# DLRM tower: embedding lookups, pairwise feature products and a three-layer MLP

A Trainium2 kernel in raw Bass, and a series of changes to it. Each change is traced through the code, then its result is given.

The batch runs in halves of 256 samples, each made of two tiles of 128, with a prologue half, a loop and a final half written out after it. Rows of 19 tables are gathered by DMA and transposed on the tensor engine. The other 7 tables stay in SBUF as high and low parts, are looked up by one-hot matmuls, and pass through `stage`. Both kinds of feature go through the two `ps_feat` banks into `feat[0]` or `feat[1]`; `products` forms the pairwise products in `ps_gram`, which are copied to `z` and packed by DMA into `zp` for the MLP, which in the loop runs one half behind. Every engine has its own instruction stream, and counting semaphores such as `emptied`, `staged_used`, `z_copied` and `mlp_copied` order writers and readers.

## The inputs

The reference program's inputs, by name, type and shape:

~~~text
r_dense_x: float32 [2048, 128]
ids: int32 [2048, 26]
tbl_0: float32 [1250, 128]
tbl_1: float32 [125000, 128]
tbl_2: float32 [1000, 128]
tbl_3: float32 [1000, 128]
tbl_4: float32 [12500, 128]
tbl_5: float32 [1250, 128]
tbl_6: float32 [12500, 128]
tbl_7: float32 [12500, 128]
tbl_8: float32 [1250, 128]
tbl_9: float32 [1250, 128]
tbl_10: float32 [12500, 128]
tbl_11: float32 [12500, 128]
tbl_12: float32 [1250, 128]
tbl_13: float32 [12500, 128]
tbl_14: float32 [1000, 128]
tbl_15: float32 [1000, 128]
tbl_16: float32 [12500, 128]
tbl_17: float32 [1000, 128]
tbl_18: float32 [12500, 128]
tbl_19: float32 [1250, 128]
tbl_20: float32 [1250, 128]
tbl_21: float32 [1250, 128]
tbl_22: float32 [1000, 128]
tbl_23: float32 [1000, 128]
tbl_24: float32 [1250, 128]
tbl_25: float32 [1000, 128]
W_top1: float32 [479, 512]
b_top1: float32 [512]
W_top2: float32 [512, 256]
b_top2: float32 [256]
W_top3: float32 [256, 1]
~~~

## The kernel

This version passes the check below.

~~~python
from contextlib import ExitStack
import numpy as np
import concourse.bass as bass
from concourse import mybir
F32 = mybir.dt.float32
F32R = mybir.dt.float32r
I32 = mybir.dt.int32
ALU = mybir.AluOpType
ACT = mybir.ActivationFunctionType
P = 128
D = 128
TABLES = 26
F = TABLES + 1
FPAD = 32
HID1, HID2 = 512, 256
HALF = 2 * P
KEPT = 7
CHUNKS, VROWS = 8, 125
PAIRS = [range(n, min(n + 2, KEPT)) for n in range(0, KEPT, 2)]
GATHERED = TABLES - KEPT
GROUPS = [range(f, min(f + 4, GATHERED)) for f in range(0, GATHERED, 4)]
TURNS = len(GROUPS)
Z_COLS = [(1, 8), (9, 6), (15, 6), (21, 6)]
Z_WIDTH = 8
GROUP = 4
BATCH = 8
BATCHES = P // GROUP // BATCH
RECTS = [(0, 2, 3, 5), (0, 5, 3, 8), (1, 0, 3, 11), (1, 3, 3, 14), (2, 0, 3, 18), (2, 3, 3, 20),
         (3, 0, 3, 24), (3, 3, 3, 26), (0, 0, 2, 2)]
RECT_AT = [sum(r[3] for r in RECTS[:n]) for n in range(len(RECTS))]
ZP_CHUNKS = 4
HALF_USES = [("pair", 0), ("pair", 1), ("tile 0", 0), ("tile 0", 1), ("pair", 2), ("tile 0", 2),
             ("tile 0", 3), ("pair", 3), ("tile 0", 4)] + [("tile 1", n) for n in range(TURNS)]
MLP_OUTS = HID1 // P + HID2 // P + 1
def turn_use(r, n):
    return len(HALF_USES) * (r // 2) + HALF_USES.index((f"tile {r % 2}", n))
def pair_use(a, p):
    return len(HALF_USES) * a + HALF_USES.index(("pair", p))
def share(a, tile):
    return (a, slice(0, HALF)) if tile is None else (a + tile, slice(P * tile, P * (tile + 1)))
def bass_dlrm_tower(nc, dense_t, ids_gathered, ids_kept, gathered, kept, w1, b1, w2, b2, w3, out):
    B = ids_gathered.shape[0]
    LOOPS = B // P // 4
    with ExitStack() as ctx:
        def sb(name, shape, dt=F32):
            return ctx.enter_context(nc.sbuf_tensor(name, shape, dt))
        def pb(name, shape):
            return ctx.enter_context(nc.psum_tensor(name, shape, F32))
        def sem(name):
            return ctx.enter_context(nc.semaphore(name))
        ident = sb("ident", [P, P])
        nought, turnstile = sb("nought", [P, 1]), sb("turnstile", [P, 4])
        row_int, row_no = sb("row_int", [P, CHUNKS], I32), sb("row_no", [P, CHUNKS])
        table_hi = sb("table_hi", [VROWS, KEPT, CHUNKS, D], F32R)
        table_lo = sb("table_lo", [VROWS, KEPT, CHUNKS, D], F32R)
        ids_now = sb("ids_now", [P, 4, GATHERED], I32)
        rows = sb("rows", [P, 2, GATHERED, D])
        ids_row = sb("ids_row", [P, KEPT, HALF], I32)
        hot = sb("hot", [P, 2, CHUNKS, HALF], F32R)
        stage = sb("stage", [P, KEPT + 1, HALF])
        feat = [sb(f"feat{i}", [P, P, FPAD]) for i in range(2)]
        z = [sb(f"z{i}", [P, Z_WIDTH, HALF]) for i in range(2)]
        zp = sb("zp", [P, ZP_CHUNKS, HALF])
        zp_hi = sb("zp_hi", [P, ZP_CHUNKS, HALF], F32R)
        zp_lo = sb("zp_lo", [P, ZP_CHUNKS, HALF], F32R)
        w1_hi, w1_lo = (sb(f"w1_{x}", [P, ZP_CHUNKS, HID1], F32R) for x in ("hi", "lo"))
        w2_hi, w2_lo = (sb(f"w2_{x}", [P, HID1 // P, HID2], F32R) for x in ("hi", "lo"))
        w3_sb = sb("w3_sb", [P, HID2 // P])
        b1_sb = sb("b1_sb", [P, HID1 // P])
        b2_sb = sb("b2_sb", [P, HID2 // P])
        hid1 = sb("hid1", [P, HID1 // P, HALF])
        hid1_hi = sb("hid1_hi", [P, HID1 // P, HALF], F32R)
        hid1_lo = sb("hid1_lo", [P, HID1 // P, HALF], F32R)
        hid2 = sb("hid2", [P, HID2 // P, HALF])
        y = sb("y", [1, HALF])
        ps_feat = [pb(f"ps_feat{i}", [P, 512]) for i in range(2)]
        ps_gram = [pb(f"ps_gram{i}", [P, BATCH, P]) for i in range(2)]
        ps_mlp = [pb(f"ps_mlp{i}", [P, 512]) for i in range(2)]
        constants_set = sem("constants_set")
        ident_ready = sem("ident_ready")
        row_no_ready = sem("row_no_ready")
        pads_ready = sem("pads_ready")
        weights_landed = sem("weights_landed")
        table_landed = [sem(f"table_landed{n}") for n in range(KEPT)]
        hi_ready, lo_ready = sem("hi_ready"), sem("lo_ready")
        ids_landed = [sem(f"ids_landed{r}") for r in range(4)]
        rows_landed = [[sem(f"rows_landed{r}_{n}") for n in range(TURNS)] for r in range(4)]
        passed = sem("passed")
        ids_row_landed = sem("ids_row_landed")
        ids_last_landed = sem("ids_last_landed")
        dense_landed = sem("dense_landed")
        hot_built = sem("hot_built")
        hot_used = sem("hot_used")
        turned = sem("turned")
        emptied = [sem("emptied0"), sem("emptied1")]
        staged_used = sem("staged_used")
        gram_done = sem("gram_done")
        z_copied = [sem("z_copied0"), sem("z_copied1")]
        packed = [sem("packed0"), sem("packed1")]
        packed_last = sem("packed_last")
        weights_hi = sem("weights_hi")
        weights_split = sem("weights_split")
        zp_free = sem("zp_free")
        zp_hi_ready = sem("zp_hi_ready")
        hid1_hi_ready, hid1_lo_ready = sem("hid1_hi_ready"), sem("hid1_lo_ready")
        mlp_done = sem("mlp_done")
        mlp_copied = sem("mlp_copied")
        y_written = sem("y_written")
        y_free = sem("y_free")
        block = ctx.enter_context(nc.Block())
        PACK_IN = 16 * (len(RECTS) + 1)
        def lent(n):
            if n < 4:
                return z[n // 2][0:VROWS, 4 * (n % 2):4 * (n % 2 + 1), :].rearrange("p c d -> p (c d)")
            s = CHUNKS * D // FPAD
            return feat[1][0:VROWS, s * (n - 4):s * (n - 3), :].rearrange("p s f -> p (s f)")
        w1_lent = z[1][:].rearrange("p c d -> p (c d)")
        w2_lent = zp[:].rearrange("p c d -> p (c d)")
        @block.sync
        def _(sp):
            def load_ids(at, r):
                sp.dma_start(ids_now[:, r, :], ids_gathered[bass.ds(at, P), :]).then_inc(ids_landed[r], 16)
            def load_ids_row(at):
                sp.dma_start(ids_row[:, 0:KEPT - 1, :], ids_kept[0:KEPT - 1, bass.ds(at, HALF)].partition_broadcast(P)
                             ).then_inc(ids_row_landed, 16)
            def load_ids_last(at):
                sp.dma_start(ids_row[:, KEPT - 1:KEPT, :], ids_kept[KEPT - 1:KEPT, bass.ds(at, HALF)]
                             .partition_broadcast(P)).then_inc(ids_last_landed, 16)
            def load_dense(at):
                sp.dma_start(stage[:, KEPT, :], dense_t[:, bass.ds(at, HALF)]).then_inc(dense_landed, 16)
            def pack(i, a, tile=None):
                if tile != 1:
                    sp.wait_ge(zp_free, 2 * i + a + 1)
                    sp.dma_start(zp[:, ZP_CHUNKS - 1, :], dense_t[:, bass.ds((2 * i + a) * HALF, HALF)]
                                 ).then_inc(packed[a], 16)
                for e in range(2):
                    extra = 1 if e == 1 and tile == 1 else 0
                    sp.wait_ge(z_copied[e], BATCHES // 2 * (4 * i + 2 * a + (2 if tile is None else tile + 1)) + extra)
                cols = share(a, tile)[1]
                done = packed_last if tile == 1 else packed[a]
                for (q, c, width, height), at in zip(RECTS, RECT_AT):
                    sp.dma_start(zp[at:at + height, 0:width, cols],
                                 z[a][FPAD * q:FPAD * q + height, c:c + width, cols]).then_inc(done, 16)
            def load_table(n):
                sp.dma_start(lent(n), kept[n].rearrange("(p c) d -> p (c d)", c=CHUNKS)
                             ).then_inc(table_landed[n], 16)
            load_ids(0, 0)
            load_ids_row(0)
            for n in range(KEPT):
                load_table(n)
            load_ids_last(0)
            for r in range(1, 4):
                load_ids(r * P, r)
            load_dense(0)
            sp.dma_start(w2_lent.rearrange("p (k m) -> p k m", m=HID2), w2.rearrange("(k p) m -> p k m", p=P)
                         ).then_inc(weights_landed, 16)
            sp.dma_start(w3_sb[:], w3).then_inc(weights_landed, 16)
            sp.dma_start(b1_sb[:], b1).then_inc(weights_landed, 16)
            sp.dma_start(b2_sb[:], b2).then_inc(y_free, 16)
            sp.wait_ge(lo_ready, 4)
            sp.dma_start(w1_lent, w1.rearrange("p c m -> p (c m)")).then_inc(weights_landed, 16)
            sp.wait_ge(hot_built, KEPT - 1)
            load_ids_row(HALF)
            sp.wait_ge(hot_built, KEPT)
            load_ids_last(HALF)
            with sp.Fori(0, LOOPS - 1) as i:
                for a in range(2):
                    sp.wait_ge(staged_used, 2 * (2 * i + a + 1))
                    load_dense((2 * i + a + 1) * HALF)
                    for r in range(2 * a, 2 * a + 2):
                        sp.wait_ge(turned, TURNS * (4 * i + r + 1))
                        load_ids((4 * i + r + 4) * P, r)
                    sp.wait_ge(hot_built, KEPT * (2 * i + a + 2) - 1)
                    load_ids_row((2 * i + a + 2) * HALF)
                    pack(i, a)
                    sp.wait_ge(hot_built, KEPT * (2 * i + a + 2))
                    load_ids_last((2 * i + a + 2) * HALF)
            sp.wait_ge(staged_used, 2 * (2 * LOOPS - 1))
            load_dense((2 * LOOPS - 1) * HALF)
            pack(LOOPS - 1, 0)
            pack(LOOPS - 1, 1, 0)
            pack(LOOPS - 1, 1, 1)
        @block.gpsimd
        def _(pool):
            def gather(i, r):
                pool.wait_ge(ids_landed[r], 16 * (i + 1))
                nc.gpsimd.tensor_tensor(turnstile[:, r:r + 1], nought[:], nought[:], ALU.add).then_inc(passed, 1)
                for n, group in enumerate(GROUPS):
                    for f in group:
                        nc.gpsimd.indirect_dma_start(
                            rows[:, r % 2, f, :], None, gathered[f],
                            bass.IndirectOffsetOnAxis(ap=ids_now[:, r, f:f + 1], axis=0),
                        ).then_inc(rows_landed[r][n], 16)
            nc.gpsimd.iota(row_int[:], [[1, CHUNKS]], base=0, channel_multiplier=CHUNKS).then_inc(row_no_ready, 1)
            pool.wait_ge(constants_set, 2)
            nc.gpsimd.affine_select(out=ident[:], in_=ident[:], compare_op=ALU.not_equal, fill=1.0, base=0,
                                    pattern=[[-1, P]], channel_multiplier=1).then_inc(ident_ready, 1)
            for r in range(4):
                if r >= 2:
                    pool.wait_ge(turned, TURNS * (r - 1))
                gather(0, r)
            with pool.Fori(1, LOOPS) as i:
                for r in range(4):
                    pool.wait_ge(turned, TURNS * (4 * i + r - 1))
                    pool.wait_ge(passed, 4 * i + r)
                    gather(i, r)
        def emptied_before(use, i, bank):
            return len(HALF_USES) * i + (use - bank + 1) // 2
        @block.tensor
        def _(pe):
            def bank_free(use, i):
                if use >= 2 or not isinstance(i, int) or i > 0:
                    pe.wait_ge(emptied[use % 2], emptied_before(use, i, use % 2))
            def turn(i, r, ns):
                for n in ns:
                    use = turn_use(r, n)
                    pe.wait_ge(rows_landed[r % 4][n], 16 * len(GROUPS[n]) * (i + r // 4 + 1))
                    bank_free(use, i)
                    for k, f in enumerate(GROUPS[n]):
                        mm = nc.tensor.transpose(ps_feat[use % 2][:, k * P:(k + 1) * P],
                                                 rows[:, r % 2, f, :], ident[:])
                    mm.then_inc(turned, 1)
            def look_up(i, a, p):
                use = pair_use(a, p)
                bank_free(use, i)
                for k, n in enumerate(PAIRS[p]):
                    if isinstance(i, int) and a == 0:
                        pe.wait_ge(lo_ready, n + 1)
                    pe.wait_ge(hot_built, KEPT * (2 * i + a) + n + 1)
                    for c in range(CHUNKS):
                        for table in (table_hi, table_lo):
                            mm = nc.tensor.matmul(ps_feat[use % 2][:, k * HALF:(k + 1) * HALF],
                                                  table[:, n, c, :], hot[0:VROWS, (KEPT * a + n) % 2, c, :],
                                                  start=(c == 0 and table is table_hi),
                                                  stop=(c == CHUNKS - 1 and table is table_lo))
                    mm.then_inc(hot_used, 1)
            def products(i, r, ms):
                if isinstance(i, int) and r < 2:
                    pe.wait_ge(pads_ready, r + 1)
                if ms[0] == 0:
                    for e in range(2):
                        pe.wait_ge(emptied[e], emptied_before(turn_use(r, TURNS - 1) + 1, i, e))
                    pe.wait_ge(staged_used, 4 * i + r + 1)
                x = feat[r % 2]
                for m in ms:
                    b = BATCHES * r + m
                    if b >= 2 or not isinstance(i, int) or i > 0:
                        pe.wait_ge(z_copied[b % 2], BATCHES * 2 * i + b // 2)
                    for c in range(BATCH):
                        s = GROUP * (BATCH * m + c)
                        mm = nc.tensor.matmul(
                            ps_gram[b % 2][:, c, 0:GROUP * F],
                            x[:, s:s + GROUP, :].rearrange("d s f -> d (s f)"),
                            x[:, s:s + GROUP, 0:F], start=True, stop=True)
                    mm.then_inc(gram_done, 1)
            def split_matmuls(result, w_hi, w_lo, x_hi, x_lo, n):
                terms = [(w, x) for w, x in ((w_hi, x_hi), (w_hi, x_lo), (w_lo, x_hi))]
                chunks = ZP_CHUNKS
                for c in range(chunks):
                    for k, (w, x) in enumerate(terms):
                        mm = nc.tensor.matmul(result, w[:, c, n * P:(n + 1) * P], x[:, c, :],
                                              start=(c == 0 and k == 0), stop=(c == chunks - 1 and k == 2))
                mm.then_inc(mlp_done, 1)
            def layer1(i, a, ns, turns=1):
                if ns[0] == 0:
                    pe.wait_ge(zp_free, 2 * i + a + turns + 1)
                for n in ns:
                    if n >= 1:
                        pe.wait_ge(mlp_copied, MLP_OUTS * (2 * i + a) + n - 1)
                    split_matmuls(ps_mlp[(MLP_OUTS * a + n) % 2][:, 0:HALF], w1_hi, w1_lo, zp_hi, zp_lo, n)
            def layer2(i, a, ns, parts=1):
                if ns[0] == 0:
                    pe.wait_ge(hid1_lo_ready, 2 * i + a + parts)
                for n in ns:
                    if n >= 1:
                        pe.wait_ge(mlp_copied, MLP_OUTS * (2 * i + a) + HID1 // P + n - 1)
                    split_matmuls(ps_mlp[(MLP_OUTS * a + HID1 // P + n) % 2][:, 0:HALF], w2_hi, w2_lo,
                                  hid1_hi, hid1_lo, n)
            def layer3(i, a):
                u = MLP_OUTS * a + MLP_OUTS - 1
                pe.wait_ge(mlp_copied, MLP_OUTS * 2 * i + u)
                for c in range(HID2 // P):
                    mm = nc.tensor.matmul(ps_mlp[u % 2][0:1, 0:HALF], w3_sb[:, c:c + 1], hid2[:, c, :],
                                          start=(c == 0), stop=(c == HID2 // P - 1))
                mm.then_inc(mlp_done, 1)
            def half(i, a, before):
                turn(i, 2 * a, [0, 1])
                look_up(i, a, 2)
                turn(i, 2 * a, [2, 3])
                look_up(i, a, 3)
                turn(i, 2 * a, [4])
                products(i, 2 * a, [0, 1])
                if before:
                    layer1(i, a - 1, [0, 1])
                products(i, 2 * a, [2, 3])
                turn(i, 2 * a + 1, [0, 1])
                if before:
                    layer1(i, a - 1, [2])
                turn(i, 2 * a + 1, [2, 3])
                if before:
                    layer1(i, a - 1, [3])
                turn(i, 2 * a + 1, [4])
                look_up(i, a + 1, 0)
                products(i, 2 * a + 1, [0, 1])
                if before:
                    layer2(i, a - 1, [0, 1])
                look_up(i, a + 1, 1)
                if before:
                    layer3(i, a - 1)
                products(i, 2 * a + 1, [2, 3])
            pe.wait_ge(ident_ready, 1)
            look_up(0, 0, 0)
            look_up(0, 0, 1)
            half(0, 0, False)
            pe.wait_ge(weights_split, 2)
            pe.wait_ge(weights_landed, 16 * 4)
            with pe.Fori(0, LOOPS - 1) as i:
                half(i, 1, True)
                half(i, 2, True)
            last = LOOPS - 1
            turn(last, 2, [0, 1])
            look_up(last, 1, 2)
            turn(last, 2, [2, 3])
            look_up(last, 1, 3)
            turn(last, 2, [4])
            products(last, 2, range(BATCHES))
            turn(last, 3, range(TURNS))
            products(last, 3, range(BATCHES))
            layer1(last, 0, [0, 1, 2, 3])
            layer2(last, 0, [0, 1], parts=HID1 // P)
            layer3(last, 0)
            layer1(last, 1, [0, 1, 2, 3], turns=2)
            layer2(last, 1, [0, 1], parts=2 * HID1 // P - 1)
            layer3(last, 1)
        LAST_ACT, LAST_DVE = (2, 3), (0, 1)
        def copy_products(eng, copy, ms, i, r, js=range(GROUP)):
            for m in ms:
                b = BATCHES * r + m
                eng.wait_ge(gram_done, BATCHES * 4 * i + b + 1)
                s = P * (r % 2) + GROUP * BATCH * m
                for j in js:
                    for q, (g, width) in enumerate(Z_COLS):
                        at = F * j + g
                        last = copy(
                            z[r // 2 % 2][FPAD * q:FPAD * (q + 1), 0:width, s + j:s + GROUP * BATCH:GROUP],
                            ps_gram[b % 2][FPAD * j:FPAD * (j + 1), :, at:at + width].rearrange("p b c -> p c b"))
                last.then_inc(z_copied[b % 2], 1)
        def copy_turned(eng, copy, ns, i, r):
            for n in ns:
                use = turn_use(r, n)
                eng.wait_ge(turned, TURNS * (4 * i + r) + n + 1)
                copy(feat[r % 2][:, :, GROUPS[n].start:GROUPS[n].stop].rearrange("d s f -> d f s"),
                     ps_feat[use % 2][:, 0:P * len(GROUPS[n])].rearrange("d (f s) -> d f s", s=P)).then_inc(emptied[use % 2], 1)
        @block.scalar
        def _(act):
            copy = nc.scalar.copy
            def stage_pair(i, a, p):
                use = pair_use(a, p)
                act.wait_ge(hot_used, KEPT * (2 * i + a) + PAIRS[p].stop)
                if a >= 1:
                    act.wait_ge(staged_used, 2 * (2 * i + a))
                copy(stage[:, PAIRS[p].start:PAIRS[p].stop, :],
                     ps_feat[use % 2][:, 0:HALF * len(PAIRS[p])].rearrange("d (f s) -> d f s", s=HALF)
                     ).then_inc(emptied[use % 2], 1)
            def split_zp(i, a, tile=None):
                run, cols = share(a, tile)
                if tile == 1:
                    act.wait_ge(packed_last, PACK_IN - 16)
                else:
                    act.wait_ge(packed[a % 2], PACK_IN * (i + a // 2 + 1))
                copy(zp_hi[:, :, cols], zp[:, :, cols]).then_inc(zp_hi_ready, 1)
            def split_hid1(i, a, n=None):
                ns = slice(0, HID1 // P) if n is None else slice(n, n + 1)
                act.wait_ge(mlp_copied, MLP_OUTS * (2 * i + a) + ns.stop)
                copy(hid1_hi[:, ns, :], hid1[:, ns, :]).then_inc(hid1_hi_ready, 1)
            def results(i, a, layer, ns):
                hid, bias, first = [(hid1, b1_sb, 0), (hid2, b2_sb, HID1 // P)][layer - 1]
                for n in ns:
                    act.wait_ge(mlp_done, MLP_OUTS * (2 * i + a) + first + n + 1)
                    nc.scalar.activation(hid[:, n, :], ps_mlp[(MLP_OUTS * a + first + n) % 2][:, 0:HALF],
                                         ACT.Relu, bias=bias[:, n:n + 1]).then_inc(mlp_copied, 1)
            def store_y(i, a):
                act.wait_ge(mlp_done, MLP_OUTS * (2 * i + a + 1))
                act.wait_ge(y_free, 16 * (2 * i + a + 1))
                copy(y[:], ps_mlp[(MLP_OUTS * a + MLP_OUTS - 1) % 2][0:1, 0:HALF]).then_inc(mlp_copied, 1)
                act.wait_ge(mlp_copied, MLP_OUTS * (2 * i + a + 1))
                act.dma_start(out[bass.ds((2 * i + a) * HALF, HALF), :].rearrange("b o -> o b"), y[:]
                              ).then_inc(y_free, 16)
            def half(i, a, before):
                copy_turned(act, copy, [0, 1], i, 2 * a)
                stage_pair(i, a, 2)
                copy_turned(act, copy, [3], i, 2 * a)
                stage_pair(i, a, 3)
                copy_turned(act, copy, [4], i, 2 * a)
                if before:
                    split_zp(i, a - 1)
                else:
                    act.wait_ge(lo_ready, KEPT)
                copy_products(act, copy, [0], i, 2 * a)
                if not before:
                    act.wait_ge(weights_landed, 16 * 4)
                    copy(w1_hi[:].rearrange("p c m -> p (c m)"), w1_lent).then_inc(weights_hi, 1)
                    copy(w2_hi[:].rearrange("p c m -> p (c m)"), w2_lent).then_inc(weights_hi, 1)
                if before:
                    results(i, a - 1, 1, [0, 1])
                copy_products(act, copy, [2], i, 2 * a)
                copy_turned(act, copy, [0, 1], i, 2 * a + 1)
                if before:
                    results(i, a - 1, 1, [2])
                copy_turned(act, copy, [2, 3], i, 2 * a + 1)
                if before:
                    results(i, a - 1, 1, [3])
                    split_hid1(i, a - 1)
                copy_turned(act, copy, [4], i, 2 * a + 1)
                stage_pair(i, a + 1, 0)
                copy_products(act, copy, [0], i, 2 * a + 1)
                if before:
                    results(i, a - 1, 2, [0, 1])
                stage_pair(i, a + 1, 1)
                if before:
                    store_y(i, a - 1)
                copy_products(act, copy, [2], i, 2 * a + 1)
            for n in range(KEPT):
                act.wait_ge(table_landed[n], 16)
                copy(table_hi[:, n, :, :].rearrange("p c d -> p (c d)"), lent(n)).then_inc(hi_ready, 1)
            stage_pair(0, 0, 0)
            stage_pair(0, 0, 1)
            half(0, 0, False)
            act.wait_ge(weights_split, 2)
            with act.Fori(0, LOOPS - 1) as i:
                half(i, 1, True)
                half(i, 2, True)
            last = LOOPS - 1
            copy_turned(act, copy, [0, 1], last, 2)
            stage_pair(last, 1, 2)
            copy_turned(act, copy, [3], last, 2)
            stage_pair(last, 1, 3)
            copy_turned(act, copy, [4], last, 2)
            split_zp(last, 0)
            copy_products(act, copy, [0, 2], last, 2)
            copy_turned(act, copy, [0, 2, 4], last, 3)
            copy_products(act, copy, [0, 2], last, 3)
            copy_products(act, copy, [3], last, 3, LAST_ACT)
            for n in range(HID1 // P):
                results(last, 0, 1, [n])
                split_hid1(last, 0, n)
            split_zp(last, 1, 0)
            split_zp(last, 1, 1)
            results(last, 0, 2, [0, 1])
            store_y(last, 0)
            for n in range(HID1 // P):
                results(last, 1, 1, [n])
                split_hid1(last, 1, n)
            results(last, 1, 2, [0, 1])
            store_y(last, 1)
            act.wait_ge(y_free, 16 * (2 * LOOPS + 1))
        @block.vector
        def _(dve):
            copy = nc.vector.tensor_copy
            def build(i, a, ns):
                if ns[0] == 0:
                    dve.wait_ge(ids_row_landed, 16 * (2 * i + a + 1))
                for n in ns:
                    if n == KEPT - 1:
                        dve.wait_ge(ids_last_landed, 16 * (2 * i + a + 1))
                    if a > 0 or n >= 2:
                        dve.wait_ge(hot_used, KEPT * (2 * i + a) + n - 1)
                    for c in range(CHUNKS):
                        op = nc.vector.tensor_scalar(hot[0:VROWS, (KEPT * a + n) % 2, c, :],
                                                     ids_row[0:VROWS, n, :],
                                                     row_no[0:VROWS, c:c + 1], None, ALU.is_equal)
                    op.then_inc(hot_built, 1)
            def take_staged(i, r):
                h = r // 2
                for e in range(2):
                    dve.wait_ge(emptied[e], emptied_before(pair_use(h, len(PAIRS) - 1) + 1, i, e))
                dve.wait_ge(dense_landed, 16 * (2 * i + h + 1))
                copy(feat[r % 2][:, :, GATHERED:F].rearrange("d s f -> d f s"),
                     stage[:, :, P * (r % 2):P * (r % 2) + P]).then_inc(staged_used, 1)
            def rest(lo, x, hi, cols=slice(None)):
                return nc.vector.tensor_tensor(lo[:, :, cols], x, hi[:, :, cols].bitcast(F32), ALU.subtract)
            def rest_zp(i, a, tile=None):
                run, cols = share(a, tile)
                dve.wait_ge(zp_hi_ready, 2 * i + run + 1)
                rest(zp_lo, zp[:, :, cols], zp_hi, cols).then_inc(zp_free, 1)
            def rest_hid1(i, a, n=None):
                ns = slice(0, HID1 // P) if n is None else slice(n, n + 1)
                before = (HID1 // P - 1) * a if n is not None else 0
                dve.wait_ge(hid1_hi_ready, 2 * i + a + 1 + before + ns.start)
                rest(hid1_lo[:, ns, :], hid1[:, ns, :], hid1_hi[:, ns, :]).then_inc(hid1_lo_ready, 1)
            def half(i, a, before):
                build(i, a, [6])
                copy_turned(dve, copy, [2], i, 2 * a)
                take_staged(i, 2 * a)
                if not before:
                    dve.wait_ge(lo_ready, KEPT)
                    nc.vector.memset(feat[1][:, :, F:FPAD], 0.0).then_inc(pads_ready, 1)
                take_staged(i, 2 * a + 1)
                if before:
                    rest_zp(i, a - 1)
                copy_products(dve, copy, [1], i, 2 * a)
                build(i, a + 1, [0, 1])
                copy_products(dve, copy, [3], i, 2 * a)
                if before:
                    rest_hid1(i, a - 1)
                else:
                    dve.wait_ge(weights_hi, 2)
                    rest(w1_lo, w1_lent.rearrange("p (c m) -> p c m", m=HID1), w1_hi).then_inc(weights_split, 1)
                    rest(w2_lo, w2_lent.rearrange("p (c m) -> p c m", m=HID2), w2_hi).then_inc(weights_split, 1)
                    dve.wait_ge(weights_split, 2)
                    nc.vector.memset(zp[P - 32:P, 2, :], 0.0).then_inc(zp_free, 1)
                build(i, a + 1, [2, 3])
                copy_products(dve, copy, [1], i, 2 * a + 1)
                build(i, a + 1, [4, 5])
                copy_products(dve, copy, [3], i, 2 * a + 1)
            nc.vector.memset(ident[:], 0.0).then_inc(constants_set, 1)
            nc.vector.memset(nought[:], 0.0).then_inc(constants_set, 1)
            nc.vector.memset(feat[0][:, :, F:FPAD], 0.0).then_inc(pads_ready, 1)
            dve.wait_ge(row_no_ready, 1)
            copy(row_no[:], row_int[:]).then_inc(row_no_ready, 1)
            dve.wait_ge(row_no_ready, 2)
            for n in range(KEPT):
                if n < KEPT - 1:
                    build(0, 0, [n])
                dve.wait_ge(hi_ready, n + 1)
                nc.vector.tensor_tensor(table_lo[:, n, :, :].rearrange("p c d -> p (c d)"), lent(n),
                                        table_hi[:, n, :, :].rearrange("p c d -> p (c d)").bitcast(F32),
                                        ALU.subtract).then_inc(lo_ready, 1)
            half(0, 0, False)
            with dve.Fori(0, LOOPS - 1) as i:
                half(i, 1, True)
                half(i, 2, True)
            last = LOOPS - 1
            build(last, 1, [6])
            copy_turned(dve, copy, [2], last, 2)
            take_staged(last, 2)
            take_staged(last, 3)
            rest_zp(last, 0)
            copy_products(dve, copy, [1, 3], last, 2)
            copy_turned(dve, copy, [1, 3], last, 3)
            copy_products(dve, copy, [1], last, 3)
            copy_products(dve, copy, [3], last, 3, LAST_DVE)
            for n in range(HID1 // P):
                rest_hid1(last, 0, n)
            rest_zp(last, 1, 0)
            rest_zp(last, 1, 1)
            for n in range(HID1 // P):
                rest_hid1(last, 1, n)
def lay_out_w1(w1, order):
    w = np.zeros((P, ZP_CHUNKS, w1.shape[1]), w1.dtype)
    i, j = np.triu_indices(F, k=1)
    row = np.full((F, F), -1)
    row[i, j] = row[j, i] = np.arange(len(i))
    for (q, first, width, height), at in zip(RECTS, RECT_AT):
        for c in range(width):
            g = Z_COLS[q][0] + first + c
            n = min(g, height)
            w[at:at + n, c] = w1[row[order[:n], order[g]]]
    w[:, ZP_CHUNKS - 1] = w1[len(i):]
    return w
def kernel(**inputs):
    import concourse.bacc as bacc
    from concourse.bass_utils import run_bass_kernel_spmd
    x = {k: np.asarray(v) for k, v in inputs.items()}
    tables = [x[f"tbl_{f}"] for f in range(TABLES)]
    kept = [f for f in range(TABLES) if len(tables[f]) == CHUNKS * VROWS][:KEPT]
    gathered = [f for f in range(TABLES) if f not in kept]
    order = np.array(gathered + kept + [TABLES])
    arrays = {"in_dense_t": np.ascontiguousarray(x["r_dense_x"].T)}
    arrays["in_ids_gathered"] = np.ascontiguousarray(x["ids"][:, gathered])
    arrays["in_ids_kept"] = np.ascontiguousarray(x["ids"][:, kept].T)
    for f in range(TABLES):
        arrays[f"in_tbl_{f}"] = tables[f]
    arrays["in_w1"] = lay_out_w1(x["W_top1"], order)
    arrays["in_b1"] = np.ascontiguousarray(x["b_top1"].reshape(-1, P).T)
    arrays["in_w2"] = x["W_top2"]
    arrays["in_b2"] = np.ascontiguousarray(x["b_top2"].reshape(-1, P).T)
    arrays["in_w3"] = np.ascontiguousarray(x["W_top3"].reshape(-1, P).T)
    nc = bacc.Bacc("TRN2", target_bir_lowering=False, num_devices=1)
    aps = {k: nc.dram_tensor(k, a.shape, mybir.dt.from_np(a.dtype), kind="ExternalInput").ap()
           for k, a in arrays.items()}
    out = nc.dram_tensor("out_y", (x["ids"].shape[0], 1), F32, kind="ExternalOutput").ap()
    bass_dlrm_tower(nc, aps["in_dense_t"], aps["in_ids_gathered"], aps["in_ids_kept"],
                    [aps[f"in_tbl_{f}"] for f in gathered], [aps[f"in_tbl_{f}"] for f in kept],
                    aps["in_w1"], aps["in_b1"], aps["in_w2"], aps["in_b2"], aps["in_w3"], out)
    r = run_bass_kernel_spmd(nc, [arrays], core_ids=[0])
    return r.results[0]["out_y"]
~~~

## The check

Each version is built for the chip and then run in the instruction-level simulator with its race detector on. The run must end, and the outputs must be finite and agree with the reference within bounds. A version can fail by a data race (a PSUM bank conflict among them), a semaphore race, a deadlock, NaN or inf, wrong values, a read of memory that it has not written, or a refusal by the build. The simulator fills memory that was never written with NaN and refuses most reads of bytes that still belong to an earlier tile.

## Change 1, to the kernel above

~~~diff
--- before.py
+++ after.py
@@ -472,11 +472,16 @@
                     op.then_inc(hot_built, 1)
             def take_staged(i, r):
                 h = r // 2
-                for e in range(2):
-                    dve.wait_ge(emptied[e], emptied_before(pair_use(h, len(PAIRS) - 1) + 1, i, e))
-                dve.wait_ge(dense_landed, 16 * (2 * i + h + 1))
-                copy(feat[r % 2][:, :, GATHERED:F].rearrange("d s f -> d f s"),
-                     stage[:, :, P * (r % 2):P * (r % 2) + P]).then_inc(staged_used, 1)
+                parts = [(0, KEPT + 1)] if r % 2 else [(0, KEPT - 1), (KEPT - 1, KEPT + 1)]
+                for first, stop in parts:
+                    pair = len(PAIRS) - (1 if stop > KEPT else 2)
+                    for e in range(2):
+                        dve.wait_ge(emptied[e], emptied_before(pair_use(h, pair) + 1, i, e))
+                    if stop > KEPT:
+                        dve.wait_ge(dense_landed, 16 * (2 * i + h + 1))
+                    op = copy(feat[r % 2][:, :, GATHERED + first:GATHERED + stop].rearrange("d s f -> d f s"),
+                              stage[:, first:stop, P * (r % 2):P * (r % 2) + P])
+                op.then_inc(staged_used, 1)
             def rest(lo, x, hi, cols=slice(None)):
                 return nc.vector.tensor_tensor(lo[:, :, cols], x, hi[:, :, cols].bitcast(F32), ALU.subtract)
             def rest_zp(i, a, tile=None):
~~~

For the first tile of each half, the change has `take_staged` copy `stage` into `feat` in two parts, the first waiting for one pair fewer. Two things are to be checked: whether the `emptied` counts awaited before the first part cover every slot of `stage` that it reads, and whether the one `staged_used` increment, on the last copy, comes after all reads of `stage` that it reports.

For an even `r`, `parts` is `(0, 6)` and `(6, 8)`. The first has `stop` 6, so `pair` is 2; pairs 0, 1 and 2 write slots 0 to 5 of `stage`, exactly the slots read. With `h` 0, `pair_use(0, 2) + 1` is 5, so the waits are 3 on `emptied[0]` (uses 0, 2, 4) and 2 on `emptied[1]` (uses 1, 3). The three pairs are uses 0, 1 and 4. `bank_free` holds each use of a bank until all earlier uses of it are emptied, so no later copy can make up a count. The second part, slots 6 and 7, awaits pair 3 and `dense_landed`.

`op` ends bound to the copy of slots 6 and 7. The Trainium skill's page "PSUM — Partial Sum Buffer" calls the vector engine's queue strict FIFO, and its page "VectorE: DVE Perf Modes" reports that one intervening vector instruction is enough for an earlier one's output not to be read stale. So the copy of slots 0 to 5 has read `stage` and written `feat` when the later copy completes. One increment per tile remains, and `2 * (2 * i + a)` in `stage_pair` still means two finished tiles per half.

Verdict: it passes the check.

Result: the version passed the check.

## Change 2, to the kernel above

~~~diff
--- before.py
+++ after.py
@@ -253,10 +253,12 @@
                             x[:, s:s + GROUP, :].rearrange("d s f -> d (s f)"),
                             x[:, s:s + GROUP, 0:F], start=True, stop=True)
                     mm.then_inc(gram_done, 1)
-            def split_matmuls(result, w_hi, w_lo, x_hi, x_lo, n):
+            def split_matmuls(result, w_hi, w_lo, x_hi, x_lo, n, part_ready=None):
                 terms = [(w, x) for w, x in ((w_hi, x_hi), (w_hi, x_lo), (w_lo, x_hi))]
                 chunks = ZP_CHUNKS
                 for c in range(chunks):
+                    if part_ready is not None:
+                        pe.wait_ge(hid1_lo_ready, part_ready + c)
                     for k, (w, x) in enumerate(terms):
                         mm = nc.tensor.matmul(result, w[:, c, n * P:(n + 1) * P], x[:, c, :],
                                               start=(c == 0 and k == 0), stop=(c == chunks - 1 and k == 2))
@@ -268,14 +270,17 @@
                     if n >= 1:
                         pe.wait_ge(mlp_copied, MLP_OUTS * (2 * i + a) + n - 1)
                     split_matmuls(ps_mlp[(MLP_OUTS * a + n) % 2][:, 0:HALF], w1_hi, w1_lo, zp_hi, zp_lo, n)
-            def layer2(i, a, ns, parts=1):
-                if ns[0] == 0:
-                    pe.wait_ge(hid1_lo_ready, 2 * i + a + parts)
+            def layer2(i, a, ns, in_parts=False):
+                part_ready = 2 * i + a + 1
+                if in_parts:
+                    part_ready += (HID1 // P - 1) * a
+                elif ns[0] == 0:
+                    pe.wait_ge(hid1_lo_ready, part_ready)
                 for n in ns:
                     if n >= 1:
                         pe.wait_ge(mlp_copied, MLP_OUTS * (2 * i + a) + HID1 // P + n - 1)
                     split_matmuls(ps_mlp[(MLP_OUTS * a + HID1 // P + n) % 2][:, 0:HALF], w2_hi, w2_lo,
-                                  hid1_hi, hid1_lo, n)
+                                  hid1_hi, hid1_lo, n, part_ready if in_parts and n == 0 else None)
             def layer3(i, a):
                 u = MLP_OUTS * a + MLP_OUTS - 1
                 pe.wait_ge(mlp_copied, MLP_OUTS * 2 * i + u)
@@ -323,14 +328,18 @@
             turn(last, 2, [2, 3])
             look_up(last, 1, 3)
             turn(last, 2, [4])
-            products(last, 2, range(BATCHES))
-            turn(last, 3, range(TURNS))
+            products(last, 2, [0, 1])
+            turn(last, 3, [0, 1])
+            products(last, 2, [2])
+            turn(last, 3, [2])
+            products(last, 2, [3])
+            turn(last, 3, [3, 4])
             products(last, 3, range(BATCHES))
             layer1(last, 0, [0, 1, 2, 3])
-            layer2(last, 0, [0, 1], parts=HID1 // P)
+            layer2(last, 0, [0, 1], in_parts=True)
             layer3(last, 0)
             layer1(last, 1, [0, 1, 2, 3], turns=2)
-            layer2(last, 1, [0, 1], parts=2 * HID1 // P - 1)
+            layer2(last, 1, [0, 1], in_parts=True)
             layer3(last, 1)
         LAST_ACT, LAST_DVE = (2, 3), (0, 1)
         def copy_products(eng, copy, ms, i, r, js=range(GROUP)):
@@ -437,8 +446,10 @@
             stage_pair(last, 1, 3)
             copy_turned(act, copy, [4], last, 2)
             split_zp(last, 0)
-            copy_products(act, copy, [0, 2], last, 2)
-            copy_turned(act, copy, [0, 2, 4], last, 3)
+            copy_products(act, copy, [0], last, 2)
+            copy_turned(act, copy, [0, 1], last, 3)
+            copy_products(act, copy, [2], last, 2)
+            copy_turned(act, copy, [2, 3, 4], last, 3)
             copy_products(act, copy, [0, 2], last, 3)
             copy_products(act, copy, [3], last, 3, LAST_ACT)
             for n in range(HID1 // P):
@@ -537,7 +548,6 @@
             take_staged(last, 3)
             rest_zp(last, 0)
             copy_products(dve, copy, [1, 3], last, 2)
-            copy_turned(dve, copy, [1, 3], last, 3)
             copy_products(dve, copy, [1], last, 3)
             copy_products(dve, copy, [3], last, 3, LAST_DVE)
             for n in range(HID1 // P):
~~~

In the last half pair, the change makes `layer2` wait for `hid1_lo` chunk by chunk, interleaves `turn` with `products`, and gives the last tile's `copy_turned` calls to the scalar engine. Two things are to be checked: whether the new orders on the tensor, scalar and vector engines let every wait be met, and whether the `ps_mlp` bank of `layer2`'s first output has been read before its first matmul.

`turn(last, 3, [0, 1])` is uses 23 and 24, which need uses 21 and 22 emptied; the scalar engine does both in `stage_pair(last, 1, 3)` and `copy_turned(act, copy, [4], last, 2)`, earlier in its stream. Its copies of groups 0 to 2 then free the banks for uses 25 to 27. It copies batches 0 and 2 in the tensor engine's order, and the vector engine copies 1 and 3. Every wait there can be met.

`layer1` leaves output 2 of half 0 in `ps_mlp[0]`, and `layer2` output 0 goes to `ps_mlp[(4 + 0) % 2]`, the same bank. `if n >= 1` skips its `mlp_copied` wait. `layer1` output 3 awaited `14 * last + 2`, which covers outputs 0 and 1 only. Chunk 0 awaits `hid1_lo_ready` at `2 * last + 1`, met by `rest_hid1(last, 0, 0)`, which depends on output 0.

So chunk 0's matmuls write the bank with no order against `results(last, 0, 1, [2])` reading it; the first wait that implies that read is chunk 2's. `layer2(last, 1, [0, 1], in_parts=True)` has the same gap on bank 1, later.

Verdict: it fails with a data race.

Result: the version failed with a data race.

~~~text
PsumBankConflict: PSUM bank conflict (core 0): Activation READ(ps_mlp0) and the earlier PE WRITE(ps_mlp0) both use PSUM bank 6, partitions 0-31, and nothing orders them: the earlier instruction is PE instruction #2207 and engine Activation is only synchronized with PE instructions through #2192. Two engines may not access one 2048-byte PSUM bank within the same 32-partition quadrant at the same time, reads included and whether or not their bytes overlap (here partitions 0-127 on PE and 0-127 on Activation): the bank is one single-ported RAM per partition and the hardware does not arbitrate. On trn2 the NEFF runs to completion and NRT reports TRAINIUM_NC_ERROR_TYPE_PSUM_COLLISION (NRT_EXEC_COMPLETED_WITH_ERR, code 1004), a colliding read can return corrupted data and a colliding Activation or DVE write is mostly dropped; measured for every pairing of a PE write, an Activation read or write and a DVE read or write in one block, clean across quadrants and across banks. Order the two with a semaphore wait, or put them on different banks. (neuron-cc's scheduler fences such pairs, in a pass concourse does not run; Tile serializes the accesses to each PSUM bank.)
[cut]
~~~

## Change 3, on top of change 1

~~~diff
--- before.py
+++ after.py
@@ -253,10 +253,12 @@
                             x[:, s:s + GROUP, :].rearrange("d s f -> d (s f)"),
                             x[:, s:s + GROUP, 0:F], start=True, stop=True)
                     mm.then_inc(gram_done, 1)
-            def split_matmuls(result, w_hi, w_lo, x_hi, x_lo, n):
+            def split_matmuls(result, w_hi, w_lo, x_hi, x_lo, n, part_ready=None):
                 terms = [(w, x) for w, x in ((w_hi, x_hi), (w_hi, x_lo), (w_lo, x_hi))]
                 chunks = ZP_CHUNKS
                 for c in range(chunks):
+                    if part_ready is not None:
+                        pe.wait_ge(hid1_lo_ready, part_ready + c)
                     for k, (w, x) in enumerate(terms):
                         mm = nc.tensor.matmul(result, w[:, c, n * P:(n + 1) * P], x[:, c, :],
                                               start=(c == 0 and k == 0), stop=(c == chunks - 1 and k == 2))
@@ -268,14 +270,16 @@
                     if n >= 1:
                         pe.wait_ge(mlp_copied, MLP_OUTS * (2 * i + a) + n - 1)
                     split_matmuls(ps_mlp[(MLP_OUTS * a + n) % 2][:, 0:HALF], w1_hi, w1_lo, zp_hi, zp_lo, n)
-            def layer2(i, a, ns, parts=1):
-                if ns[0] == 0:
-                    pe.wait_ge(hid1_lo_ready, 2 * i + a + parts)
+            def layer2(i, a, ns, in_parts=False):
+                part_ready = 2 * i + a + 1
+                if in_parts:
+                    part_ready += (HID1 // P - 1) * a
+                elif ns[0] == 0:
+                    pe.wait_ge(hid1_lo_ready, part_ready)
                 for n in ns:
-                    if n >= 1:
-                        pe.wait_ge(mlp_copied, MLP_OUTS * (2 * i + a) + HID1 // P + n - 1)
+                    pe.wait_ge(mlp_copied, MLP_OUTS * (2 * i + a) + HID1 // P + n - 1)
                     split_matmuls(ps_mlp[(MLP_OUTS * a + HID1 // P + n) % 2][:, 0:HALF], w2_hi, w2_lo,
-                                  hid1_hi, hid1_lo, n)
+                                  hid1_hi, hid1_lo, n, part_ready if in_parts and n == 0 else None)
             def layer3(i, a):
                 u = MLP_OUTS * a + MLP_OUTS - 1
                 pe.wait_ge(mlp_copied, MLP_OUTS * 2 * i + u)
@@ -323,14 +327,18 @@
             turn(last, 2, [2, 3])
             look_up(last, 1, 3)
             turn(last, 2, [4])
-            products(last, 2, range(BATCHES))
-            turn(last, 3, range(TURNS))
+            products(last, 2, [0, 1])
+            turn(last, 3, [0, 1])
+            products(last, 2, [2])
+            turn(last, 3, [2])
+            products(last, 2, [3])
+            turn(last, 3, [3, 4])
             products(last, 3, range(BATCHES))
             layer1(last, 0, [0, 1, 2, 3])
-            layer2(last, 0, [0, 1], parts=HID1 // P)
+            layer2(last, 0, [0, 1], in_parts=True)
             layer3(last, 0)
             layer1(last, 1, [0, 1, 2, 3], turns=2)
-            layer2(last, 1, [0, 1], parts=2 * HID1 // P - 1)
+            layer2(last, 1, [0, 1], in_parts=True)
             layer3(last, 1)
         LAST_ACT, LAST_DVE = (2, 3), (0, 1)
         def copy_products(eng, copy, ms, i, r, js=range(GROUP)):
@@ -437,8 +445,10 @@
             stage_pair(last, 1, 3)
             copy_turned(act, copy, [4], last, 2)
             split_zp(last, 0)
-            copy_products(act, copy, [0, 2], last, 2)
-            copy_turned(act, copy, [0, 2, 4], last, 3)
+            copy_products(act, copy, [0], last, 2)
+            copy_turned(act, copy, [0, 1], last, 3)
+            copy_products(act, copy, [2], last, 2)
+            copy_turned(act, copy, [2, 3, 4], last, 3)
             copy_products(act, copy, [0, 2], last, 3)
             copy_products(act, copy, [3], last, 3, LAST_ACT)
             for n in range(HID1 // P):
@@ -542,7 +552,6 @@
             take_staged(last, 3)
             rest_zp(last, 0)
             copy_products(dve, copy, [1, 3], last, 2)
-            copy_turned(dve, copy, [1, 3], last, 3)
             copy_products(dve, copy, [1], last, 3)
             copy_products(dve, copy, [3], last, 3, LAST_DVE)
             for n in range(HID1 // P):
~~~

The change makes the last `layer2` calls wait per chunk, extends the `mlp_copied` wait to every `layer2` output, interleaves the last `turn` and `products`, and moves all of the last tile's `copy_turned` work to the scalar engine. Two things are to be checked: whether the `mlp_copied` count frees the `ps_mlp` bank that output 0 overwrites, and whether `part_ready + c` covers chunk `c` of `hid1_hi` and `hid1_lo`.

The parity of `MLP_OUTS * a + HID1 // P + n` picks the bank, so `layer2` output 0 reuses the bank of `layer1` output 2, and output 1 that of output 3. Every `mlp_copied` increment comes from the scalar engine, in output order. Counted from the start of the half, the wait is 3 for output 0, so outputs 0, 1 and 2 have been read, and 4 for output 1. Both banks are free when written.

The loop calls `rest_hid1` once per half, so `hid1_lo_ready` stands at `2 * last` after it. `rest_hid1(last, 0, n)` raises it to `2 * last + 1 + n`, and `part_ready + c` is `2 * last + 1 + c`. For half 1 both are `2 * last + 5` plus the chunk. Each of these subtractions awaited `hid1_hi_ready` for its chunk, so both parts are covered; output 1 follows chunk 3's wait.

The scalar engine alone empties uses 23 to 27, five increments, bringing both banks to the `14 * last + 14` that `products(last, 3, range(BATCHES))` awaits.

Verdict: it passes the check.

Result: the version passed the check.

## Change 4, on top of change 3

~~~diff
--- before.py
+++ after.py
@@ -552,6 +552,7 @@
             take_staged(last, 3)
             rest_zp(last, 0)
             copy_products(dve, copy, [1, 3], last, 2)
+            copy_turned(dve, copy, [1, 3], last, 3)
             copy_products(dve, copy, [1], last, 3)
             copy_products(dve, copy, [3], last, 3, LAST_DVE)
             for n in range(HID1 // P):
~~~

The change adds a vector-engine `copy_turned` of groups 1 and 3 of the last tile, while the scalar engine's calls for that tile stay as they are. Two things are to be checked: whether all writes to the same columns of `feat[1]` are ordered, and whether the `emptied` counts that `turn` and `products` await still mean that every earlier use of `ps_feat` has been copied.

The scalar engine's calls `copy_turned(act, copy, [0, 1], last, 3)` and `copy_turned(act, copy, [2, 3, 4], last, 3)` write columns 4 to 7 (group 1) and 12 to 15 (group 3) of `feat[1]`. The added vector call writes the same columns. In `copy_turned` each side awaits only `turned`, so these writes are unordered, which is a fault in itself.

Groups 1 and 3 are uses 24 and 26, both in `ps_feat[0]`. For use 26, `bank_free` awaits `emptied[0]` at `14 * last + 13`, the number of even uses through 24, and the scalar copy of use 24 supplies the last of them alone. The vector engine gets to its copy after `copy_products(dve, copy, [1, 3], last, 2)`, which orders it behind the tensor engine's work up to `products(last, 2, [3])` and no further. The tensor engine's next work is `turn(last, 3, [3, 4])`, so its transposes write `ps_feat[0]` with no order against the vector read of group 1.

That read precedes the same copy's write to `feat[1]`, so the bank is met first. The doubled increment also lifts the count to `14 * last + 14` without use 26 being copied.

Verdict: it fails with a data race.

Result: the version failed with a data race.

~~~text
PsumBankConflict: PSUM bank conflict (core 0): DVE READ(ps_feat0) and the earlier PE WRITE(ps_feat0) both use PSUM bank 0, partitions 0-31, and nothing orders them: the earlier instruction is PE instruction #2121 and engine DVE is only synchronized with PE instructions through #2117. Two engines may not access one 2048-byte PSUM bank within the same 32-partition quadrant at the same time, reads included and whether or not their bytes overlap (here partitions 0-127 on PE and 0-127 on DVE): the bank is one single-ported RAM per partition and the hardware does not arbitrate. On trn2 the NEFF runs to completion and NRT reports TRAINIUM_NC_ERROR_TYPE_PSUM_COLLISION (NRT_EXEC_COMPLETED_WITH_ERR, code 1004), a colliding read can return corrupted data and a colliding Activation or DVE write is mostly dropped; measured for every pairing of a PE write, an Activation read or write and a DVE read or write in one block, clean across quadrants and across banks. Order the two with a semaphore wait, or put them on different banks. (neuron-cc's scheduler fences such pairs, in a pass concourse does not run; Tile serializes the accesses to each PSUM bank.)
[cut]
~~~

## Change 5, on top of change 3

~~~diff
--- before.py
+++ after.py
@@ -482,16 +482,11 @@
                     op.then_inc(hot_built, 1)
             def take_staged(i, r):
                 h = r // 2
-                parts = [(0, KEPT + 1)] if r % 2 else [(0, KEPT - 1), (KEPT - 1, KEPT + 1)]
-                for first, stop in parts:
-                    pair = len(PAIRS) - (1 if stop > KEPT else 2)
-                    for e in range(2):
-                        dve.wait_ge(emptied[e], emptied_before(pair_use(h, pair) + 1, i, e))
-                    if stop > KEPT:
-                        dve.wait_ge(dense_landed, 16 * (2 * i + h + 1))
-                    op = copy(feat[r % 2][:, :, GATHERED + first:GATHERED + stop].rearrange("d s f -> d f s"),
-                              stage[:, first:stop, P * (r % 2):P * (r % 2) + P])
-                op.then_inc(staged_used, 1)
+                for e in range(2):
+                    dve.wait_ge(emptied[e], emptied_before(pair_use(h, len(PAIRS) - 1) + 1, i, e))
+                dve.wait_ge(dense_landed, 16 * (2 * i + h + 1))
+                copy(feat[r % 2][:, :, GATHERED:F].rearrange("d s f -> d f s"),
+                     stage[:, :, P * (r % 2):P * (r % 2) + P]).then_inc(staged_used, 1)
             def rest(lo, x, hi, cols=slice(None)):
                 return nc.vector.tensor_tensor(lo[:, :, cols], x, hi[:, :, cols].bitcast(F32), ALU.subtract)
             def rest_zp(i, a, tile=None):
~~~

The change puts `take_staged` back to a single copy of all of `stage` per tile, after one set of waits on `emptied` and `dense_landed`. Two things are to be checked: whether those waits cover all four pairs and the dense slot before `stage` is read, and whether `staged_used` still rises once per tile, as `stage_pair`, `products` and `load_dense` count it.

`pair_use(h, len(PAIRS) - 1) + 1` is `14 * h + 8`, so both `emptied` waits are `14 * i + 7 * h + 4`. In a half, bank 0 has uses 0, 2, 4 and 6 up to there and bank 1 has uses 1, 3, 5 and 7; the four pairs are uses 0, 1, 4 and 7. `bank_free` keeps the uses of a bank in order, so these counts mean that `stage_pair` has written slots 0 to 6. Use 5 is the vector engine's own `copy_turned` of group 2, which stands before `take_staged`, and `build` of table 6 stands there too, so pair 3 can be looked up. Slot 7 is covered by `dense_landed` at `16 * (2 * i + h + 1)`, one load of 16 per half.

The single copy carries `.then_inc(staged_used, 1)`, so tile `r` brings the count to `4 * i + r + 1`, the value `products` awaits. `stage_pair` awaits `2 * (2 * i + a)` and `load_dense` `2 * (2 * i + a + 1)`: two tiles per half, each increment made by the one copy that reads all eight slots.

Verdict: it passes the check.

Result: the version passed the check.
